# A change to a kernel

A Trainium2 kernel in raw Bass. Each change is traced through the code before it is run; then its result is given, and at the end why.

## The inputs

The reference program's inputs, by name, type and shape:

~~~text
x: float32 [6250, 256]
src: int32 [100000]
dst: int32 [100000]
edge_attr_16: float32 [100000, 16]
edge_attr_4: float32 [100000, 4]
L0_gnn_W_n: float32 [256, 256]
L0_gnn_attn_l: float32 [8, 32, 4]
L0_gnn_attn_r: float32 [8, 32, 4]
L0_gnn_attn_m: float32 [8, 16, 4]
L1_gnn_pW0: float32 [256, 256]
L1_gnn_pb0: float32 [256]
L1_gnn_lW0: float32 [256, 256]
L1_gnn_lb0: float32 [256]
L1_gnn_rW0: float32 [256, 256]
L1_gnn_pW1: float32 [256, 256]
L1_gnn_pb1: float32 [256]
L1_gnn_lW1: float32 [256, 256]
L1_gnn_lb1: float32 [256]
L1_gnn_rW1: float32 [256, 256]
L1_gnn_pW2: float32 [256, 256]
L1_gnn_pb2: float32 [256]
L1_gnn_lW2: float32 [256, 256]
L1_gnn_lb2: float32 [256]
L1_gnn_rW2: float32 [256, 256]
L1_gnn_ln_w: float32 [256]
L1_gnn_ln_b: float32 [256]
~~~

## The kernel

This version passes the check below. Parts that the changes do not touch are left out, as marked.

~~~python
import numpy as np
import concourse.bass as bass
from concourse import mybir
from contextlib import ExitStack
from itertools import count
fp32 = mybir.dt.float32
int32 = mybir.dt.int32
uint8 = mybir.dt.uint8
ALU = mybir.AluOpType
ACT = mybir.ActivationFunctionType
AX = mybir.AxisListType
P = 128
N, E, D = 6250, 100000, 256
HEADS, HD, KINDS, FEATS = 8, 32, 4, 16
LAYERS = 3
BLOCKS = -(-N // P)
# ... lines 17 to 65 left out
ZEROS = 476
ZERO_STORES = 14
# ... lines 68 to 91 left out
class Count:
    def __init__(self, sem, buffers):
        self.sem, self.buffers = sem, buffers
    def done(self, n):
        return self.buffers + n + 1
    def free(self, n):
        return n + 1
# ... lines 99 to 104 left out
        sem = nc.alloc_semaphore(f"{name}_{key}")
# ... lines 106 to 120 left out
def prepare(nc, m, a):
    stack, block, s = phase(nc, "prepare", zeroed=0, iota=0, dv=0, weights=None, left_in=None, right_in=None, edge_weights=None, indices=None, others=None, pairs=None,
                            x0=None, x1=None, x2=None, x3=None, x4=None, x5=None, x6=None, put0=None, put1=None,
                            tr_w=0, wt_done=0, fold=0, folded=0, stats=0, mv=0, sqrt=0, rstd=0, shift=0, h=0, trans=0, ht=0,
                            mm=0, evac=0, sides=0, blank=0, conv=0, flag=0, flag_far=0, odd=0,
# ... lines 126 to 136 left out
    with stack:
        @block.gpsimd
        def _(pool):
# ... lines 140 to 143 left out
            pool.wait_ge(s["zeroed"].sem, 1)
# ... lines 145 to 199 left out
        def _(sp):
            def load(out, in_):
                sp.dma_start(out, in_).then_inc(s["others"], 16)
            def load_rows(g):
                rows = x_g[g:g + 1].rearrange("o p j d -> (o p) j d")
                sp.dma_start(m.root[:, g * GROUP:(g + 1) * GROUP, :], rows).then_inc(s[f"x{g}"], 16)
            def load_layer(l):
                for half, w in ((0, f"L1_gnn_pW{l}"), (1, f"L1_gnn_rW{l}")):
                    load(m.w_pr[:, l, :, half * D:(half + 1) * D], a[w].rearrange("(k p) n -> p k n", p=P))
                for half, w in ((0, f"L1_gnn_pb{l}"), (1, f"L1_gnn_lb{l}")):
                    load(m.bias[:, l, half * D:(half + 1) * D], a[w][None, :].to_broadcast([P, D]))
                load(m.w_l[:, l], a[f"L1_gnn_lW{l}"].rearrange("(k p) n -> p k n", p=P))
            def store(g, first, end):
                at = g * GROUP
                sp.wait_ge(s["evac"].sem, s["evac"].done(at + end - 1))
# ... lines 215 to 234 left out
        def _(act):
            act.wait_ge(s["zeroed"].sem, 1)
# ... lines 237 to 239 left out
            def root_of(g):
# ... lines 241 to 243 left out
                nc.scalar.activation(m.std[:, g, :], m.mv[:, g, :, 1], ACT.Sqrt, bias=m.eps_ln[:, 0:1]).then_inc(s["sqrt"].sem, 1)
            def normed(n):
# ... lines 246 to 248 left out
                nc.scalar.activation(m.root[:, n, :], m.root[:, n, :], ACT.Relu,
                                     bias=m.shift[:, g, j:j + 1], scale=m.rstd[:, g, j:j + 1]).then_inc(s["h"].sem, 1)
            def turned(q):
# ... lines 252 to 254 left out
                nc.scalar.activation(m.node_hT[:, q % 3, 0:pair_cols(q)], m.ps[:, q % 3, 0:pair_cols(q)],
                                     ACT.Copy).then_inc(s["ht"].sem, 1)
            def sides(n):
                act.wait_ge(s["evac"].sem, s["evac"].done(n))
                rows_free(act, n)
                nc.scalar.activation(m.node_rows[:, n // GROUP % 2, n % GROUP, WIDE:ROW + 32], product(n)[:, D:D + 64],
                                     ACT.Copy).then_inc(s["sides"].sem, 1)
# ... lines 262 to 275 left out
        def _(dve):
            def statistics(n):
# ... lines 278 to 280 left out
                nc.vector.bn_stats(m.node_bn[:, g, j, :], m.root[:, n, :]).then_inc(s["stats"].sem, 1)
# ... lines 282 to 291 left out
            def evacuate(n):
# ... lines 293 to 296 left out
                nc.vector.tensor_copy(m.node_rows[:, n // GROUP % 2, n % GROUP, 0:WIDE].rearrange("p (h c) -> p h c", c=HW)[:, :, 0:HD],
                                      product(n)[:, 0:D].rearrange("p (h c) -> p h c", c=HD)).then_inc(s["evac"].sem, 1)
# ... lines 299 to 371 left out
            nc.vector.memset(m.attn_diag[:], 0.0).then_inc(s["zeroed"].sem, 1)
# ... lines 373 to 418 left out
        def _(pe):
            def turn(q):
                if q >= 3:
                    pe.wait_ge(s["ht"].sem, s["ht"].done(q - 3))
                for n in range(2 * q, min(2 * q + 2, BLOCKS)):
                    pe.wait_ge(s["h"].sem, s["h"].done(n))
                    for k in range(2):
                        at = (n % 2 * 2 + k) * P
                        last = nc.tensor.transpose(m.ps[:, q % 3, at:at + P], m.root[:, n, k * P:(k + 1) * P], m.ident[:])
                last.then_inc(s["trans"].sem, 1)
            def multiply(n):
                q, at = divmod(n, 2)
                pe.wait_ge(s["ht"].sem, s["ht"].done(q))
# ... lines 432 to 483 left out
    counted, before = s["counted"].sem, 5 * r - 2 if r else 0
# ... lines 485 to 511 left out
NODE_SEMS = dict(htrans=1, ht=1, proj=1, evac=1, relu=0, put=None, put_free=1)
# ... lines 513 to 530 left out
        last = nc.tensor.transpose(m.ps[:, bank, k * P:(k + 1) * P], rows[:, k * P:(k + 1) * P], m.ident[:])
    return last
def project_transposed(nc, act, m, s, n):
    act.wait_ge(s["htrans"].sem, s["htrans"].done(n))
    act.wait_ge(s["proj"].sem, s["proj"].free(n))
    nc.scalar.activation(m.b_hT[:], m.ps[:, 4, 0:D], ACT.Copy).then_inc(s["ht"].sem, 1)
def project_relu(nc, act, m, s, n):
    act.wait_ge(s["evac"].sem, s["evac"].done(n))
    nc.scalar.activation(m.b_msg[:], m.b_msg[:], ACT.Relu).then_inc(s["relu"].sem, 1)
def project_transpose(nc, pe, m, s, n):
    pe.wait_ge(s["h"].sem, s["h"].done(n))
    pe.wait_ge(s["ht"].sem, s["ht"].free(n))
    transpose_block(nc, m, 4, m.b_h).then_inc(s["htrans"].sem, 1)
def project_multiply(nc, pe, m, s, l, n):
    pe.wait_ge(s["ht"].sem, s["ht"].done(n))
    pe.wait_ge(s["evac"].sem, s["evac"].free(n))
    for k in range(2):
        last = nc.tensor.matmul(m.ps[:, 5, :], m.b_hT[:, k * P:(k + 1) * P], m.w_pr[:, l, k, :], start=(k == 0), stop=(k == 1))
    last.then_inc(s["proj"].sem, 1)
def project_bias(nc, dve, m, s, l, n):
    dve.wait_ge(s["proj"].sem, s["proj"].done(n))
    dve.wait_ge(s["put_free"].sem, s["put_free"].free(n))
    nc.vector.tensor_tensor(m.b_msg[:], m.ps[:, 5, 0:D], m.bias[:, l, 0:D], ALU.add)
    nc.vector.tensor_tensor(of_block(m.root, n), m.ps[:, 5, D:2 * D], m.bias[:, l, D:2 * D], ALU.add).then_inc(s["evac"].sem, 1)
def project_store(sp, m, s, table, n):
    sp.wait_ge(s["relu"].sem, s["relu"].done(n))
    sp.dma_start(block_rows(table, n), m.b_msg[:]).then_inc(s["put"], 16)
# ... lines 558 to 569 left out
def norm_sqrt(nc, act, m, s, n):
    act.wait_ge(s["mv"].sem, s["mv"].done(n))
    nc.scalar.activation(m.b_std[:], m.b_mv[:, 1:2], ACT.Sqrt, bias=m.eps_ln[:, 0:1]).then_inc(s["std"].sem, 1)
def norm_apply(nc, act, m, s, rows, func, n):
    act.wait_ge(s["shift"].sem, s["shift"].done(n))
    act.wait_ge(s["h_free"].sem, s["h_free"].free(n))
    nc.scalar.activation(m.b_h[:], rows, func, bias=m.b_shift[:, 0:1], scale=m.b_rstd[:, 0:1]).then_inc(s["h"].sem, 1)
# ... lines 577 to 590 left out
        last = nc.vector.scalar_tensor_tensor(y, cube, 1.5, y, ALU.add, ALU.mult)
        last.then_inc(newton if i + 2 < NEWTON else s["inv_norm"].sem, 1)
class AttentionNodes:
    sems = dict(NODE_SEMS, **NORM_SEMS, sums=None, floors=0, recips=0, norm=1, x1=1, x1_put=None, x1_free=1, h=1)
    @staticmethod
    def sync(nc, sp, m, a, s):
        def first(n):
            pass
        def second(n):
            if there(n + 1):
                sp.wait_ge(s["x1"].sem, s["x1"].free(n + 1))
                sp.dma_start(m.b_sums[:, 0:SUMC], block_rows(m.sums, n + 1)).then_inc(s["sums"], 16)
                sp.dma_start(m.b_x[:], block_rows(a["x"], n + 1)).then_inc(s["sums"], 16)
            if there(n):
                sp.wait_ge(s["x1"].sem, s["x1"].done(n))
                sp.dma_start(block_rows(m.x1, n), m.b_o[:]).then_inc(s["x1_put"], 16)
# ... lines 607 to 624 left out
    def vector(nc, dve, m, s):
# ... lines 626 to 628 left out
        def second(n):
# ... lines 630 to 638 left out
            nc.vector.reciprocal(m.inv_deg[:, bass.ds(n, 1)], m.b_degree[:])
            nc.vector.reciprocal(m.b_weight[:], m.b_weight[:]).then_inc(s["recips"].sem, 1)
            dve.wait_ge(s["recips"].sem, s["recips"].done(n))
            dve.wait_ge(s["x1_free"].sem, s["x1_free"].free(n))
            dve.wait_ge(s["h"].sem, s["h"].free(n))
            nc.vector.tensor_tensor(m.b_o[:].rearrange("p (h c) -> p h c", c=HD), heads[:, :, 0:HD],
                                    m.b_weight[:, :, None].to_broadcast([P, HEADS, HD]), ALU.mult).then_inc(s["norm"].sem, 1)
            dve.wait_ge(s["norm"].sem, s["norm"].done(n))
            nc.vector.tensor_tensor(m.b_o[:], m.b_o[:], m.b_x[:], ALU.add).then_inc(s["x1"].sem, 1)
            hold(dve, s["x1"].sem, s["x1"].done(n))
            norm_statistics(nc, dve, m, s, m.b_o[:], n)
        return first, second
    @staticmethod
    def scalar(nc, act, m, s):
        def first(n):
            if there(n - 1):
                norm_apply(nc, act, m, dict(s, h_free=s["htrans"]), m.b_o[:], ACT.Relu, n - 1)
# ... lines 656 to 663 left out
class LayerNodes:
# ... lines 665 to 671 left out
    def sync(self, nc, sp, m, a, s):
# ... lines 673 to 681 left out
        def second(n):
            if there(n + 1):
                sp.wait_ge(s["atrans"].sem, s["atrans"].free(n + 1))
# ... lines 685 to 689 left out
    def tensor(self, nc, pe, m, s):
        def first(n):
            if not self.final and there(n - 1):
                project_transpose(nc, pe, m, s, n - 1)
            if there(n):
                pe.wait_ge(s["agg"], 16 * n + 16)
                pe.wait_ge(s["at"].sem, s["at"].free(n))
                transpose_block(nc, m, 0, m.b_sums).then_inc(s["atrans"].sem, 1)
        def second(n):
            if there(n):
                pe.wait_ge(s["at"].sem, s["at"].done(n))
                pe.wait_ge(s["o"].sem, s["o"].free(n))
# ... lines 702 to 708 left out
    def vector(self, nc, dve, m, s):
# ... lines 710 to 712 left out
        def second(n):
            if there(n):
                dve.wait_ge(s["lmm"].sem, s["lmm"].done(n))
                nc.vector.scalar_tensor_tensor(m.b_o[:], m.ps[:, 2, 0:D], m.inv_deg[:, bass.ds(n, 1)], of_block(m.root, n),
# ... lines 717 to 723 left out
            if self.final:
                dve.wait_ge(s["inv_norm"].sem, s["inv_norm"].done(n))
                nc.vector.tensor_scalar(m.b_ey[:], m.b_o[:], m.b_inv_norm[:, 0:1], None, ALU.mult).then_inc(s["y"].sem, 1)
# ... lines 727 to 737 left out
    def scalar(self, nc, act, m, s):
        def first(n):
# ... lines 740 to 743 left out
            if there(n):
                act.wait_ge(s["atrans"].sem, s["atrans"].done(n))
                act.wait_ge(s["lmm"].sem, s["lmm"].free(n))
                nc.scalar.activation(m.b_aT[:], m.ps[:, 0, 0:D], ACT.Copy).then_inc(s["at"].sem, 1)
        def second(n):
            if there(n):
                act.wait_ge(s["o"].sem, s["o"].done(n))
                nc.scalar.activation(m.b_ey[:], m.b_o[:], ACT.Square, accum_out=m.b_norm2[:, 0:1]).then_inc(s["norm2"].sem, 1)
                if not self.final:
                    act.wait_ge(s["inv_norm"].sem, s["inv_norm"].done(n))
                    act.wait_ge(s["htrans"].sem, s["htrans"].free(n))
                    nc.scalar.activation(m.b_h[:], m.b_o[:], ACT.Silu, scale=m.b_inv_norm[:, 0:1]).then_inc(s["h"].sem, 1)
# ... lines 756 to 760 left out
    stack, block, s = phase(nc, name, **nodes.sems)
# ... lines 762 to 807 left out
class Sweep:
    def __init__(self, l):
        self.l, self.final = l, l == LAYERS - 1
        self.chunk0 = l * WORK
        self.slot0 = l * BLOCKS
        self.step0 = l * STEPS
        self.pass0 = l * PASSES
    def block(self, i):
        return ORDER[i]
# ... lines 817 to 825 left out
        for q in range(WORK):
            chunk(q)
        for i in range(BLOCKS - 1, BLOCKS + 2):
            first(i)
            second(i)
def quad_tiles(v):
    q, r = divmod(v % (WORK * DEPTH), DEPTH)
    return chunk_tiles(q)[r::DEPTH]
def lanes_of(q):
    return -(-len(chunk_tiles(q)) // DEPTH)
def landed(v):
    return 16 * sum(len(quad_tiles(x)) for x in range(v % QUADS, v + 1, QUADS))
def ring_pieces(at, cols):
    pieces = []
    while cols > 0:
        some = min(cols, TURNED - at % TURNED)
        pieces.append((at % TURNED, some))
        at, cols = at + some, cols - some
    return pieces
def pair_runs(x):
    first, second = 2 * x % STEPS % BLOCKS, (2 * x + 1) % STEPS % BLOCKS
    return [(0, first, 2)] if second else [(0, first, 1), (1, second, 1)]
def pair_landed(x):
    return 16 * sum(len(pair_runs(y)) for y in range(x % HELD_PAIRS, x + 1, HELD_PAIRS))
def layers(nc, m, a):
    stack, block, s = phase(nc, "layers", rows0=None, rows1=None, rows2=None, rows3=None, rows4=None, rows5=None, rows6=None,
                            rows7=None, rows8=None, rows9=None, placed=0,
                            consts=0, places=None, onehot=0, summed=2, kept=2, flipped=2, merged=1,
                            small0=None, small1=None, pair0=None, pair1=None, pair2=None, pair3=None,
                            cast=0, streamed=0, turned=1,
# ... lines 856 to 862 stand in the diff
        if l:
            for parity in range(2):
                eng.wait_ge(s[f"put{parity}"], 16 * ((BLOCKS * l + 1 - parity) // 2))
    def message_free(eng, u):
        if u >= 2:
            eng.wait_ge(s[f"put{u % 2}"], 16 * (u // 2))
    with stack:
        @block.gpsimd
        def _(pool):
            for w in sweeps:
                table_done(pool, w.l)
                for v in range(w.chunk0 * DEPTH, (w.chunk0 + WORK) * DEPTH):
                    k = v % QUADS
                    if v >= QUADS:
                        pool.wait_ge(s["summed"].sem, s["summed"].done((v - QUADS) // DEPTH))
                    for j, t in enumerate(quad_tiles(v)):
                        pool.indirect_dma_start(m.quad_ring[:, k, j, :], None, m.tables[w.l],
                                                bass.IndirectOffsetOnAxis(ap=m.src[:, t:t + 1], axis=0)).then_inc(s[f"rows{k}"], 16)
        @block.sync
        def _(sp):
            def bunch(g):
                if g >= LAYERS * STEPS // BUNCH:
                    return
                if g >= BUNCHES:
                    sp.wait_ge(s["cast"].sem, s["cast"].done((g - BUNCHES + 1) * BUNCH - 1))
                d = g * BUNCH % STEPS
                j, part = d % BLOCKS, d // BLOCKS
                sp.dma_start(m.a_small[:, g % BUNCHES, :, 0:PASS_COLS[part]],
                             m.adj[j * P:(j + BUNCH) * P, PASS_AT[part]:PASS_AT[part] + PASS_COLS[part]].rearrange("(j p) d -> p j d", p=P)
                             ).then_inc(s[f"small{g % BUNCHES}"], 16)
# ... lines 893 to 903 left out
            def x1_in(w, i):
# ... lines 905 to 908 left out
                else:
                    sp.wait_ge(s["htrans"].sem, s["htrans"].done(w.slot0 - 1))
                sp.dma_start(final_x[i % 2], block_rows(m.x1, w.block(i))).then_inc(s[f"kept{i % 2}"], 16)
            def second(w, i):
                if w.final:
                    if w.there(i - 1):
                        sp.wait_ge(s["out"].sem, s["out"].done(i - 1))
                        sp.dma_start(block_rows(a["out"], w.block(i - 1)), m.l_msg[:, (i - 1) % 2, :]).then_inc(s[f"saved{(i - 1) % 2}"], 16)
                    x1_in(w, i + 1)
                elif w.there(i - 2):
                    u = w.slot0 + i - 2
                    sp.wait_ge(s["relu"].sem, s["relu"].done(u))
                    sp.dma_start(block_rows(m.tables[w.l + 1], w.block(i - 2)), m.l_msg[:, u % 2, :]).then_inc(s[f"put{u % 2}"], 16)
# ... lines 922 to 942 left out
        def _(pe):
            def sweep_step(w, d):
# ... lines 945 to 948 left out
                if j == 0:
                    pe.wait_ge(s["turned"].sem, s["turned"].free(w.pass0 + d // BLOCKS))
                for half in range(2):
                    last = nc.tensor.matmul(m.ps[:, 2 + half, 0:cols], m.m_rows[:, u % HELD_ROWS, half * P:(half + 1) * P], m.a_rows[:, k, 0:cols],
                                            start=(j == 0), stop=(j == BLOCKS - 1))
                last.then_inc(s["streamed"].sem, 1)
            def flip(w, q):
                u, rows = w.chunk0 + q, lanes_of(q) * LANE
                pe.wait_ge(s["kept"].sem, s["kept"].done(u))
                pe.wait_ge(s["placed"].sem, s["placed"].done(u))
                pe.wait_ge(s["merged"].sem, s["merged"].free(u))
                for k in range(2):
                    last = nc.tensor.matmul(m.ps[:, 1, k * VIEW:(k + 1) * VIEW], m.kept_sums[0:rows, u % 2, k * P:(k + 1) * P],
                                            m.lane_put[0:rows, u % 2, :], start=True, stop=True)
                last.then_inc(s["flipped"].sem, 1)
            def turn(w, i):
                if w.final or not w.there(i):
                    return
                u = w.slot0 + i
                pe.wait_ge(s["h"].sem, s["h"].done(u))
                pe.wait_ge(s["ht"].sem, s["ht"].free(u))
                transpose_block(nc, m, 4, m.b_h).then_inc(s["htrans"].sem, 1)
            def combine(w, i, q=None):
                if not w.there(i):
                    return
                n = w.block(i)
                if w.dense(i):
                    pe.wait_ge(s["turned"].sem, s["turned"].done(w.pass0 + part_of(n * P)))
                    at = n * P - PASS_AT[part_of(n * P)]
                    sides = [m.agg_t[:, k, at:at + P] for k in range(2)]
# ... lines 979 to 986 stand in the diff
            def project(w, i):
                if w.final or not w.there(i):
                    return
                u = w.slot0 + i
# ... lines 991 to 997 stand in the diff
                combine(w, i)
                project(w, i - 1)
            for w in sweeps:
                done = 0
                while done < DENSE_EARLY:
                    sweep_step(w, done)
                    done += 1
                def chunk(q):
                    u, i = w.chunk0 + q, w.slot_at(q)
                    def sums(r):
                        v = u * DEPTH + r
                        pe.wait_ge(s[f"rows{v % QUADS}"], landed(v))
                        for j in range(len(quad_tiles(v))):
                            final = r == DEPTH - 1 or j >= len(quad_tiles(v + 1))
                            last = nc.tensor.matmul(m.ps[j * LANE:(j + 1) * LANE, 6 + u % 2, 0:D], m.lane_hot[:, u % 2, j * DEPTH + r, :],
                                                    m.quad_ring[:, v % QUADS, j, :], start=(r == 0), stop=final)
                        if r == DEPTH - 1:
                            last.then_inc(s["summed"].sem, 1)
                    def dense(end):
                        nonlocal done
                        while done < end:
                            sweep_step(w, done)
                            done += 1
                    def node():
                        if i is not None:
                            turn(w, i - 1)
                            dense((done + steps_done(q) + 1) // 2)
                            combine(w, i, q)
                        dense(steps_done(q))
# ... lines 1027 to 1032 left out
                    pe.wait_ge(s["kept"].sem, s["kept"].free(u))
# ... lines 1034 to 1045 left out
        def _(dve):
            def compare(w, q):
                u, tiles = w.chunk0 + q, chunk_tiles(q)
                dve.wait_ge(s["summed"].sem, s["summed"].free(u))
                at = tiles[0] - FIRST_TILE
                nc.vector.tensor_tensor(m.lane_hot[:, u % 2, 0:len(tiles), :], m.iota_row[:, None, 0:LANE].to_broadcast([P, len(tiles), LANE]),
                                        m.dst_at[:, at:at + len(tiles)][:, :, None].to_broadcast([P, len(tiles), LANE]),
                                        ALU.is_equal).then_inc(s["onehot"].sem, 1)
            def put_at(w, q):
                u = w.chunk0 + q
                if u >= 2:
                    dve.wait_ge(s["flipped"].sem, s["flipped"].done(u - 2))
                nc.vector.tensor_scalar(m.lane_put[:, u % 2, :], m.iota_row[:], m.lane_at[:, q:q + 1], None,
                                        ALU.is_equal).then_inc(s["placed"].sem, 1)
            def merge(w, q):
                u, base = w.chunk0 + q, window_base(q)
                again = 2 * MARGIN if q else 0
                fresh = min(window_cols(q), BLOCKS * P - base) - again
                sides = m.ps[:, 1, 0:2 * VIEW].rearrange("p (k n) -> p k n", k=2)
                dve.wait_ge(s["flipped"].sem, s["flipped"].done(u))
                if u:
                    dve.wait_ge(s["merged"].sem, s["merged"].done(u - 1))
                leaving = (base + again + fresh - 1) // P - TURNED // P
                if leaving >= DENSE_BLOCKS:
                    dve.wait_ge(s["lmm"].sem, s["lmm"].done(w.slot0 + ORDER.index(leaving)))
                elif w.l:
                    dve.wait_ge(s["lmm"].sem, s["lmm"].done(w.slot0 - 1))
                done = 0
                for start, cols, add in [(*x, True) for x in ring_pieces(base, again)] + [(*x, False) for x in ring_pieces(base + again, fresh)]:
                    here, new = m.turned_sums[:, :, start:start + cols], sides[:, :, done:done + cols]
                    last = nc.vector.tensor_tensor(here, here, new, ALU.add) if add else nc.vector.tensor_copy(here, new)
                    done += cols
# ... lines 1078 to 1095 stand in the diff
                    return
                dve.wait_ge(s["norm2"].sem, s["norm2"].done(u))
                nc.vector.tensor_scalar(m.b_norm2[:], m.b_norm2[:], NORM_EPS * NORM_EPS, None, ALU.max).then_inc(s["floor"].sem, 1)
                dve.wait_ge(s["floor"].sem, s["floor"].done(u))
                inverse_sqrt(nc, dve, m, s, u)
            def finish(w, i):
                u, x, y = w.slot0 + i, final_x[i % 2], m.l_msg[:, i % 2, :]
                mean, var = m.b_mv[:, 0:1], m.b_mv[:, 1:2]
                dve.wait_ge(s["o"].sem, s["o"].done(u))
                norm_statistics(nc, dve, m, s, m.b_o[:], i)
                dve.wait_ge(s["mv"].sem, s["mv"].done(i))
                nc.vector.scalar_tensor_tensor(m.b_degree[:], mean, mean, var, ALU.mult, ALU.add).then_inc(s["square"].sem, 1)
                dve.wait_ge(s["square"].sem, s["square"].done(i))
                nc.vector.tensor_scalar(m.b_degree[:], m.b_degree[:], float(D), NORM_EPS * NORM_EPS, ALU.mult, ALU.max).then_inc(s["length"].sem, 1)
                dve.wait_ge(s["length"].sem, s["length"].done(i))
                nc.vector.scalar_tensor_tensor(m.b_norm2[:], m.b_degree[:], LN_EPS, var, ALU.mult, ALU.add).then_inc(s["floor"].sem, 1)
                dve.wait_ge(s["floor"].sem, s["floor"].done(u))
                inverse_sqrt(nc, dve, m, s, u)
                dve.wait_ge(s["inv_norm"].sem, s["inv_norm"].done(u))
                nc.vector.scalar_tensor_tensor(m.b_shift[:], mean, -1.0, m.b_inv_norm[:], ALU.mult, ALU.mult).then_inc(s["shift"].sem, 1)
                dve.wait_ge(s[f"kept{i % 2}"], 16 * (i // 2 + 1))
                nc.vector.tensor_tensor(x, x, m.ln_b[:], ALU.add).then_inc(s["biased"].sem, 1)
                dve.wait_ge(s["h"].sem, s["h"].done(u))
                nc.vector.tensor_tensor(y, y, m.ln_w[:], ALU.mult).then_inc(s["scaled"].sem, 1)
                dve.wait_ge(s["scaled"].sem, s["scaled"].done(i))
                dve.wait_ge(s["biased"].sem, s["biased"].done(i))
                nc.vector.tensor_tensor(y, y, x, ALU.add).then_inc(s["out"].sem, 1)
            dve.wait_ge(s["places"], 16)
            for w in sweeps:
                compare(w, 0)
                put_at(w, 0)
                def chunk(q):
                    i = w.slot_at(q)
                    if q + 1 < WORK:
                        compare(w, q + 1)
                    if q:
                        merge(w, q - 1)
                    if q + 1 < WORK:
                        put_at(w, q + 1)
                    if i is not None:
                        first(w, i)
                        second(w, i)
                def late(i):
                    if i == BLOCKS - 1:
                        merge(w, WORK - 1)
                    first(w, i)
                w.walk(chunk, late, lambda i: second(w, i))
        @block.scalar
        def _(act):
            def keep(w, q):
                u = w.chunk0 + q
                act.wait_ge(s["summed"].sem, s["summed"].done(u))
                act.wait_ge(s["flipped"].sem, s["flipped"].free(u))
                rows = lanes_of(q) * LANE
                nc.scalar.activation(m.kept_sums[0:rows, u % 2, :], m.ps[0:rows, 6 + u % 2, 0:D], ACT.Copy).then_inc(s["kept"].sem, 1)
            def first(w, i):
                if w.final:
                    return
# ... lines 1154 to 1161 stand in the diff
                    nc.scalar.activation(m.l_msg[:, u % 2, :], m.l_msg[:, u % 2, :], ACT.Relu).then_inc(s["relu"].sem, 1)
            def second(w, i):
                if not w.there(i):
                    return
                u = w.slot0 + i
                if not w.final:
                    act.wait_ge(s["o"].sem, s["o"].done(u))
                    nc.scalar.activation(m.b_ey[:], m.b_o[:], ACT.Square, accum_out=m.b_norm2[:, 0:1]).then_inc(s["norm2"].sem, 1)
                    act.wait_ge(s["inv_norm"].sem, s["inv_norm"].done(u))
                    act.wait_ge(s["htrans"].sem, s["htrans"].free(u))
                    nc.scalar.activation(m.b_h[:], m.b_o[:], ACT.Silu, scale=m.b_inv_norm[:, 0:1]).then_inc(s["h"].sem, 1)
                    return
                act.wait_ge(s["shift"].sem, s["shift"].done(i))
                if i >= 2:
                    act.wait_ge(s[f"saved{i % 2}"], 16 * (i // 2))
                else:
                    for parity in range(2):
                        act.wait_ge(s[f"put{parity}"], 16 * ((w.slot0 + 1 - parity) // 2))
                nc.scalar.activation(m.l_msg[:, i % 2, :], m.b_o[:], ACT.Identity, bias=m.b_shift[:, 0:1],
                                     scale=m.b_inv_norm[:, 0:1]).then_inc(s["h"].sem, 1)
            def turn(w, part):
                act.wait_ge(s["streamed"].sem, s["streamed"].done(w.step0 + (part + 1) * BLOCKS - 1))
                used = w.slot0 + (ORDER.index(PASS_AT[part] // P - 1) if part else ORDER.index(DENSE_BLOCKS - 1) - BLOCKS)
                if used >= 0:
                    act.wait_ge(s["lmm"].sem, s["lmm"].done(used))
                cols = PASS_COLS[part]
                for k in range(2):
                    last = nc.scalar.activation(m.agg_t[:, k, 0:cols], m.ps[:, 2 + k, 0:cols], ACT.Copy)
                last.then_inc(s["turned"].sem, 1)
            def cast(u):
# ... lines 1192 to 1196 left out
                nc.scalar.activation(m.a_rows[:, u % STREAM, 0:cols], m.a_small[:, g % BUNCHES, j, 0:cols], ACT.Copy).then_inc(s["cast"].sem, 1)
# ... lines 1198 to 1217 left out
def attention(nc, m, a):
    stack, block, s = phase(nc, "attend", rows0=None, rows1=None, rows2=None, rows3=None, rows4=None, rows5=None, rows6=None,
# ... lines 1220 to 1224 left out
                            h=0, x1_put=None, htrans=0, ht=0, proj=0, evac=0, relu=0, put=None,
                            keys=None, zeros=0, zeroed=None, counted=0, built=None)
# ... lines 1227 to 1249 left out
    with stack:
        @block.gpsimd
        def _(pool):
            placed = 0
            for c in range(CHUNKS):
# ... lines 1255 to 1257 left out
                if c >= BUILD_FROM:
                    if not placed:
                        pool.wait_ge(s["counted"].sem, COUNTED + 2)
                        pool.wait_ge(s["zeroed"], 16 * ZERO_STORES)
# ... lines 1262 to 1267 left out
        def _(sp):
# ... lines 1269 to 1298 left out
            def x1_out(n):
                sp.wait_ge(s["x1"].sem, s["x1"].done(n))
                sp.dma_start(block_rows(m.x1, n), m.b_o[:]).then_inc(s["x1_put"], 16)
            def message_out(n):
                sp.wait_ge(s["relu"].sem, s["relu"].done(n))
                sp.dma_start(block_rows(m.tables[0], n), m.b_msg[:]).then_inc(s["put"], 16)
# ... lines 1305 to 1314 left out
            for c in range(steps):
# ... lines 1316 to 1321 left out
                if ZERO_FROM <= c < ZERO_FROM + ZERO_STORES:
                    if c == ZERO_FROM:
                        sp.wait_ge(s["zeros"].sem, 1)
                    pieces = BLOCKS * DENSE // (4 * ZEROS * ZERO_STORES)
                    first = (c - ZERO_FROM) * pieces * 4 * ZEROS
                    sp.dma_start(m.adj.rearrange("(p r) d -> p (r d)", p=P)[:, first:first + pieces * 4 * ZEROS].rearrange("p (k n) -> p k n", k=pieces),
                                 m.zero_rows[:, None, :].to_broadcast([P, pieces, 4 * ZEROS])).then_inc(s["zeroed"], 16)
# ... lines 1329 to 1340 left out
        def _(pe):
# ... lines 1342 to 1373 left out
                pe.wait_ge(s["bwd"].sem, s["bwd"].done(c))
                nc.tensor.transpose(m.ps[:, 1, 512 - cols:512], m.seg_max, m.ident[0:cols, 0:cols]).then_inc(s["mt"].sem, 1)
            def sum_tiles(c, tiles):
                parity, k = c % 2, c % RING
                if tiles[0] == 0:
                    pe.wait_ge(s["denoms"].sem, s["denoms"].done(c))
                    pe.wait_ge(s["weighed"].sem, s["weighed"].done(c))
                    pe.wait_ge(s["onehot"].sem, s["onehot"].done(c))
                    pe.wait_ge(s["kept"].sem, s["kept"].free(c))
                for t in tiles:
                    last = nc.tensor.matmul(m.ps[:, 6 + parity, 0:SUMC], m.one_hot[:, parity, t, :], m.ring[:, k, t, 0:SUMC],
                                            start=(t == 0), stop=(c == 0 and t == TILES - 1))
                if tiles[-1] < TILES - 1:
                    return
                if c:
                    pe.wait_ge(s["kept"].sem, s["kept"].done(c - 1))
                    pe.wait_ge(s["shifted"].sem, s["shifted"].done(c - 1))
                    last = nc.tensor.matmul(m.ps[:, 6 + parity, 0:SUMC], m.shift_mat[:, parity, :], m.sums_out[:, 1 - parity, :],
                                            start=False, stop=True)
                last.then_inc(s["summed"].sem, 1)
            def sum_tile(c, t):
                if 0 <= c < CHUNKS:
                    sum_tiles(c, range(t, t + 1))
            def turn(n):
                pe.wait_ge(s["h"].sem, s["h"].done(n))
                if n:
                    pe.wait_ge(s["ht"].sem, s["ht"].done(n - 1))
                transpose_block(nc, m, 4, m.b_h).then_inc(s["htrans"].sem, 1)
            def project(n):
                pe.wait_ge(s["ht"].sem, s["ht"].done(n))
# ... lines 1404 to 1410 stand in the diff
                if 0 <= c - 2 < CHUNKS:
                    sum_tiles(c - 2, range(HELD, TILES))
                if 0 <= c + 3 < CHUNKS:
                    kinds_of(c + 3)
                kind_tiles(c + 3, range(0, 4))
                if 0 <= c + 1 < CHUNKS:
                    to_heads(c + 1)
                if 0 <= c < CHUNKS:
                    to_edges(c)
                sum_tile(c - 1, 0)
                kind_tiles(c + 3, range(4, 5))
                sum_tile(c - 1, 1)
                kind_tiles(c + 3, range(5, 6))
                sum_tile(c - 1, 2)
                kind_tiles(c + 3, range(6, TILES))
                if 0 <= c + 3 < CHUNKS:
                    left_of(c + 3)
                sum_tile(c - 1, 3)
                sum_tile(c - 1, 4)
                for n in at_step(c, 3):
                    project(n)
                for n in at_step(c, 2):
                    turn(n)
        @block.vector
        def _(dve):
            def score_of(c):
                k = c % EDGES
                at, cols = score_at(c), TILES * HEADS
                kinds4 = m.ps[:, 0, 0:TILES * 32].rearrange("p (t h n) -> p t h n", t=TILES, n=KINDS)
                prod4 = m.kinds.rearrange("p (t h n) -> p t h n", t=TILES, n=KINDS)
# ... lines 1441 to 1483 left out
                                        weights[:, :, :, None].to_broadcast([P, TILES, HEADS, HD]),
                                        ALU.mult).then_inc(s["weighed"].sem, 1)
            def node(n):
                dve.wait_ge(s["sums"], 32 * n + 32)
                heads = m.b_sums[:, 0:WIDE].rearrange("p (h c) -> p h c", c=HW)
                nc.vector.tensor_scalar(m.b_degree[:], m.b_sums[:, WIDE:SUMC], 1.0, None, ALU.max)
                nc.vector.tensor_scalar(m.b_weight[:], heads[:, :, HD], 1.0e-30, None, ALU.max).then_inc(s["floors"].sem, 1)
                dve.wait_ge(s["floors"].sem, s["floors"].done(n))
                nc.vector.reciprocal(m.inv_deg[:, n:n + 1], m.b_degree[:])
                nc.vector.reciprocal(m.b_weight[:], m.b_weight[:]).then_inc(s["recips"].sem, 1)
                dve.wait_ge(s["recips"].sem, s["recips"].done(n))
                if n:
                    dve.wait_ge(s["x1_put"], 16 * n)
                    dve.wait_ge(s["h"].sem, s["h"].done(n - 1))
                nc.vector.tensor_tensor(m.b_o[:].rearrange("p (h c) -> p h c", c=HD), heads[:, :, 0:HD],
                                        m.b_weight[:, :, None].to_broadcast([P, HEADS, HD]), ALU.mult).then_inc(s["norm"].sem, 1)
                dve.wait_ge(s["norm"].sem, s["norm"].done(n))
                nc.vector.tensor_tensor(m.b_o[:], m.b_o[:], m.b_x[:], ALU.add).then_inc(s["x1"].sem, 1)
            def node_norm(n):
                dve.wait_ge(s["x1"].sem, s["x1"].done(n))
                norm_statistics(nc, dve, m, s, m.b_o[:], n)
                dve.wait_ge(s["mv"].sem, s["mv"].done(n))
                nc.vector.tensor_scalar(m.b_norm2[:], m.b_mv[:, 1:2], LN_EPS, None, ALU.add).then_inc(s["var"].sem, 1)
                dve.wait_ge(s["var"].sem, s["var"].done(n))
                inverse_sqrt(nc, dve, m, s, n)
                dve.wait_ge(s["inv_norm"].sem, s["inv_norm"].done(n))
                nc.vector.scalar_tensor_tensor(m.b_shift[:], m.b_mv[:, 0:1], -1.0, m.b_inv_norm[:],
                                               ALU.mult, ALU.mult).then_inc(s["shift"].sem, 1)
            def biased(n):
# ... lines 1513 to 1520 stand in the diff
            dve.wait_ge(s["consts"].sem, 1)
            for c in range(-4, steps):
                if 0 <= c - 1 < CHUNKS:
                    below_max(c - 1)
                if 0 <= c + 2 < CHUNKS:
                    score_of(c + 2)
                if 0 <= c < CHUNKS:
                    run_maxima(c)
                if 0 <= c - 1 < CHUNKS:
                    weigh(c - 1)
                if c >= COUNT_FROM:
                    piece = c - COUNT_FROM
                    if piece < 3 * RUN_PARTS:
                        count_piece(nc, dve, m, s, piece)
                    elif piece == 3 * RUN_PARTS:
                        place_cells(nc, dve, m, s)
                for n in at_step(c, 1):
                    node_norm(n)
# ... lines 1539 to 1546 stand in the diff
        @block.scalar
        def _(act):
            def soften(c):
                act.wait_ge(s["diff"].sem, s["diff"].done(c))
                if c >= 2:
                    act.wait_ge(s["weighed"].sem, s["weighed"].done(c - 2))
                nc.scalar.activation(m.weights[:, c % 2], m.diff, ACT.Exp, scale=1.0 / 3.0).then_inc(s["expd"].sem, 1)
                nc.scalar.activation(ring_heads[c % RING][:, :, :, HD], m.diff.rearrange("p (t h) -> p t h", h=HEADS), ACT.Exp,
                                     scale=1.0 / 3.0).then_inc(s["denoms"].sem, 1)
            def other_side(c):
                act.wait_ge(s[f"ends{c % ENDS}"], 16 * (c // ENDS + 1))
                if c:
                    act.wait_ge(s["right"].sem, s["right"].done(c - 1))
                nc.scalar.activation(m.one_hotT, m.dst_bc[:, c % ENDS, :], ACT.Abs, bias=m.window_p[:, c:c + 1],
                                     scale=-1.0).then_inc(s["distance"].sem, 1)
                act.wait_ge(s["distance"].sem, s["distance"].done(c))
                nc.scalar.activation(m.one_hotT, m.one_hotT, ACT.Relu, bias=1.0, scale=-1.0).then_inc(s["oht"].sem, 1)
            def own_side(c):
                if c >= 2:
                    act.wait_ge(s["summed"].sem, s["summed"].done(c - 2))
                for t in range(TILES):
                    at = c * TILES + t
                    last = nc.scalar.activation(m.one_hot[:, c % 2, t, :], m.iota_row[:, 0:P], ACT.Abs,
                                                bias=m.dst_rel[:, at:at + 1], scale=-1.0)
                last.then_inc(s["apart"].sem, 1)
                act.wait_ge(s["apart"].sem, s["apart"].done(c))
                nc.scalar.activation(m.one_hot[:, c % 2], m.one_hot[:, c % 2], ACT.Relu, bias=1.0, scale=-1.0).then_inc(s["onehot"].sem, 1)
            def keep(c):
                act.wait_ge(s["summed"].sem, s["summed"].done(c))
                if c >= 2:
                    act.wait_ge(s[f"store{c % 2}"], 16 * (c // 2))
                nc.scalar.activation(m.sums_out[:, c % 2, :], m.ps[:, 6 + c % 2, 0:SUMC], ACT.Copy).then_inc(s["kept"].sem, 1)
            def normed(n):
                act.wait_ge(s["shift"].sem, s["shift"].done(n))
                if n:
                    act.wait_ge(s["htrans"].sem, s["htrans"].done(n - 1))
                nc.scalar.activation(m.b_h[:], m.b_o[:], ACT.Relu, bias=m.b_shift[:, 0:1],
# ... lines 1584 to 1592 stand in the diff
            for c in range(-4, steps):
                if 0 <= c - 1 < CHUNKS:
                    soften(c - 1)
                if 0 <= c - 2 < CHUNKS:
                    keep(c - 2)
                for n in at_step(c, 3):
                    turned(n)
                if 0 <= c < CHUNKS:
                    own_side(c)
                if 0 <= c + 4 < CHUNKS:
                    other_side(c + 4)
                for n in at_step(c, 1):
                    normed(n)
                for n in at_step(c, 4):
                    positive(n)
def any_tile(nc, m, a, name, cols, table, into, attend):
    stack, block, s = phase(nc, name, edges=None, edges_free=1, index=0, got=None, scores=0, sT=0, sTc=0, rowmax=0,
                            same=0, first=0, uniq=0, work=0, ready=0, put=None, summed=0, merged=0, expd=0)
    weigh = attend == "sum"
    tiles = CHUNKS * TILES
    with stack:
        @block.sync
        def _(sp):
            with sp.Fori(0, tiles) as t:
                sp.wait_ge(s["edges_free"].sem, s["edges_free"].free(t))
                sp.dma_start(m.g_dst_bc, m.dst_tiles[bass.ds(t, 1)].to_broadcast([P, P])).then_inc(s["edges"], 16)
                sp.dma_start(m.g_featT, a["feat_tiles"][bass.ds(t, 1)].rearrange("o f e -> (o f) e")).then_inc(s["edges"], 16)
                sp.dma_start(m.g_mask, a["mask_tiles"][bass.ds(t, 1)].rearrange("o p n -> (o p) n")).then_inc(s["edges"], 16)
        @block.gpsimd
        def _(pool):
# ... lines 1623 to 1725 left out
    stack, block, s = phase(nc, "dests", loaded=None)
# ... lines 1727 to 1732 left out
    stack, block, s = phase(nc, "fill", filled=0, stored=None)
# ... lines 1734 to 1743 left out
def build(nc, a):
# ... lines 1745 to 1760 left out
    with ExitStack() as ctx:
# ... lines 1762 to 1775 left out
        m.w_pr = sb("w_pr", [P, LAYERS, 2, 2 * D])
        m.w_l = sb("w_l", [P, LAYERS, 2, D])
        m.bias = sb("bias", [P, LAYERS, 2 * D])
# ... lines 1779 to 1788 left out
        m.inv_deg = sb("inv_deg", [P, BLOCKS])
        m.root = sb("root", [P, BLOCKS, D])
# ... lines 1791 to 1795 left out
        root = m.root[:].rearrange("p b c -> p (b c)")
# ... lines 1797 to 1801 left out
        m.same = part(root, RUN_PART * SWEEP)
        m.later, m.earlier, m.some = part(root, OWN), part(root, OWN), part(root, OWN)
        m.zero_floats = root[:, BLOCKS * D - ZEROS:]
        m.zero_rows = m.zero_floats.bitcast(uint8)
        assert at[0] <= BLOCKS * D - ZEROS
# ... lines 1807 to 1812 left out
        m.b_o = sb("block_o", [P, D])
        m.b_h = sb("block_h", [P, D])
        m.b_hT = sb("block_hT", [P, D])
        m.b_aT = sb("block_aT", [P, D])
        m.b_ey = sb("block_ey", [P, D])
        m.b_msg = sb("block_msg", [P, D])
# ... lines 1819 to 1893 left out
        m.l_msg = part(work, 2 * D).rearrange("p (k n) -> p k n", k=2)
# ... lines 1895 to 1902 left out
        m.g_scores = root[:, 0:CHUNKS * TILES * HEADS].rearrange("p (t h) -> p t h", h=HEADS)
# ... lines 1904 to 1914 left out
        m.ps = ctx.enter_context(nc.psum_tensor("ps", [P, 8, 512], fp32))
# ... lines 1916 to 1979 left out
~~~

## The check

Each version is built for the chip and then run in the instruction-level simulator with its race detector on. The run must end, and the outputs must be finite and agree with the reference within bounds. A version can fail by a data race, a semaphore race, a deadlock, NaN or inf, wrong values, a read of memory that it has not written, or a refusal by the build. The simulator fills memory that was never written with NaN and refuses most reads of bytes that still belong to an earlier tile.

## Change 1, to the kernel above

~~~diff
--- before.py
+++ after.py
@@ -856,7 +856,7 @@
                             lmm=1, o=1, norm2=0, floor=0, newton=0, inv_norm=0, h=1,
                             htrans=1, ht=1, proj=1, evac=1, relu=0, put0=None, put1=None,
                             stats=0, mv=0, square=0, length=0, shift=0, kept0=None, kept1=None, biased=0, scaled=0, out=1,
-                            saved0=None, saved1=None)
+                            own=0, rooted=0, saved0=None, saved1=None)
     sweeps = [Sweep(l) for l in range(LAYERS)]
     final_x = [m.b_x[:], m.b_h[:]]
     def table_done(eng, l):
@@ -979,8 +979,12 @@
                 else:
                     at = n * P % TURNED
                     sides = [m.turned_sums[:, k, at:at + P] for k in range(2)]
+                pe.wait_ge(s["o"].sem, s["o"].free(w.slot0 + i))
+                for k in range(2):
+                    last = nc.tensor.matmul(m.ps[:, 0, D:2 * D], m.root[:, n, k * P:(k + 1) * P], m.w_pr[:, w.l, k, D:2 * D],
+                                            start=(k == 0), stop=(k == 1))
+                last.then_inc(s["own"].sem, 1)
                 pe.wait_ge(s["merged"].sem, s["merged"].done(w.chunk0 + (q - 1 if q is not None else WORK - 1)))
-                pe.wait_ge(s["o"].sem, s["o"].free(w.slot0 + i))
                 for k in range(2):
                     last = nc.tensor.matmul(m.ps[:, 0, 0:D], sides[k], m.w_l[:, w.l, k, :], start=(k == 0), stop=(k == 1))
                 last.then_inc(s["lmm"].sem, 1)
@@ -991,7 +995,7 @@
                 pe.wait_ge(s["ht"].sem, s["ht"].done(u))
                 pe.wait_ge(s["evac"].sem, s["evac"].free(u))
                 for k in range(2):
-                    last = nc.tensor.matmul(m.ps[:, 5, :], m.b_hT[:, k * P:(k + 1) * P], m.w_pr[:, w.l + 1, k, :],
+                    last = nc.tensor.matmul(m.ps[:, 5, 0:D], m.root[:, w.block(i), k * P:(k + 1) * P], m.w_pr[:, w.l + 1, k, 0:D],
                                             start=(k == 0), stop=(k == 1))
                 last.then_inc(s["proj"].sem, 1)
             def second(w, i):
@@ -1078,18 +1082,20 @@
                 last.then_inc(s["merged"].sem, 1)
             def first(w, i):
                 if not w.final and w.there(i - 2):
-                    u, n = w.slot0 + i - 2, w.block(i - 2)
+                    u = w.slot0 + i - 2
                     dve.wait_ge(s["proj"].sem, s["proj"].done(u))
                     message_free(dve, u)
-                    nc.vector.tensor_tensor(m.l_msg[:, u % 2, :], m.ps[:, 5, 0:D], m.bias[:, w.l + 1, 0:D], ALU.add)
-                    nc.vector.tensor_tensor(m.root[:, n, :], m.ps[:, 5, D:2 * D], m.bias[:, w.l + 1, D:2 * D],
+                    nc.vector.tensor_tensor(m.l_msg[:, u % 2, :], m.ps[:, 5, 0:D], m.bias[:, w.l + 1, 0:D],
                                             ALU.add).then_inc(s["evac"].sem, 1)
             def second(w, i):
                 if not w.there(i):
                     return
                 u, n = w.slot0 + i, w.block(i)
+                dve.wait_ge(s["own"].sem, s["own"].done(u))
+                nc.vector.tensor_tensor(m.b_o[:], m.ps[:, 0, D:2 * D], m.bias[:, w.l, D:2 * D], ALU.add).then_inc(s["rooted"].sem, 1)
                 dve.wait_ge(s["lmm"].sem, s["lmm"].done(u))
-                nc.vector.scalar_tensor_tensor(m.b_o[:], m.ps[:, 0, 0:D], m.inv_deg[:, n:n + 1], m.root[:, n, :],
+                dve.wait_ge(s["rooted"].sem, s["rooted"].done(u))
+                nc.vector.scalar_tensor_tensor(m.b_o[:], m.ps[:, 0, 0:D], m.inv_deg[:, n:n + 1], m.b_o[:],
                                                ALU.mult, ALU.add).then_inc(s["o"].sem, 1)
                 if w.final:
                     finish(w, i)
@@ -1154,8 +1160,7 @@
                 if w.there(i - 1):
                     u = w.slot0 + i - 1
                     act.wait_ge(s["htrans"].sem, s["htrans"].done(u))
-                    act.wait_ge(s["proj"].sem, s["proj"].free(u))
-                    nc.scalar.activation(m.b_hT[:], m.ps[:, 4, 0:D], ACT.Copy).then_inc(s["ht"].sem, 1)
+                    nc.scalar.activation(m.root[:, w.block(i - 1), :], m.ps[:, 4, 0:D], ACT.Copy).then_inc(s["ht"].sem, 1)
                 if w.there(i - 2):
                     u = w.slot0 + i - 2
                     act.wait_ge(s["evac"].sem, s["evac"].done(u))
@@ -1404,7 +1409,7 @@
                 if n:
                     pe.wait_ge(s["evac"].sem, s["evac"].done(n - 1))
                 for k in range(2):
-                    last = nc.tensor.matmul(m.ps[:, 5, :], m.b_hT[:, k * P:(k + 1) * P], m.w_pr[:, 0, k, :],
+                    last = nc.tensor.matmul(m.ps[:, 5, 0:D], m.root[:, n, k * P:(k + 1) * P], m.w_pr[:, 0, k, 0:D],
                                             start=(k == 0), stop=(k == 1))
                 last.then_inc(s["proj"].sem, 1)
             for c in range(-4, steps):
@@ -1513,8 +1518,7 @@
                 dve.wait_ge(s["proj"].sem, s["proj"].done(n))
                 if n:
                     dve.wait_ge(s["put"], 16 * n)
-                nc.vector.tensor_tensor(m.b_msg[:], m.ps[:, 5, 0:D], m.bias[:, 0, 0:D], ALU.add)
-                nc.vector.tensor_tensor(m.root[:, n, :], m.ps[:, 5, D:2 * D], m.bias[:, 0, D:2 * D], ALU.add).then_inc(s["evac"].sem, 1)
+                nc.vector.tensor_tensor(m.b_msg[:], m.ps[:, 5, 0:D], m.bias[:, 0, 0:D], ALU.add).then_inc(s["evac"].sem, 1)
             nc.vector.memset(m.score, 0.0)
             nc.vector.memset(m.zero_floats, 0.0).then_inc(s["zeros"].sem, 1)
             nc.vector.tensor_copy(m.step_att, m.step[:]).then_inc(s["consts"].sem, 1)
@@ -1539,8 +1543,6 @@
                 for n in at_step(c, 0):
                     node(n)
                 for n in at_step(c, 4):
-                    if n == BLOCKS - -(-ZEROS // D):
-                        dve.wait_ge(s["zeroed"], 16 * ZERO_STORES)
                     biased(n)
                 if 0 < c < CHUNKS:
                     shifting(c)
@@ -1584,9 +1586,9 @@
                                      scale=m.b_inv_norm[:, 0:1]).then_inc(s["h"].sem, 1)
             def turned(n):
                 act.wait_ge(s["htrans"].sem, s["htrans"].done(n))
-                if n:
-                    act.wait_ge(s["proj"].sem, s["proj"].done(n - 1))
-                nc.scalar.activation(m.b_hT[:], m.ps[:, 4, 0:D], ACT.Copy).then_inc(s["ht"].sem, 1)
+                if n == BLOCKS - -(-ZEROS // D):
+                    act.wait_ge(s["zeroed"], 16 * ZERO_STORES)
+                nc.scalar.activation(m.root[:, n, :], m.ps[:, 4, 0:D], ACT.Copy).then_inc(s["ht"].sem, 1)
             def positive(n):
                 act.wait_ge(s["evac"].sem, s["evac"].done(n))
                 nc.scalar.activation(m.b_msg[:], m.b_msg[:], ACT.Relu).then_inc(s["relu"].sem, 1)
~~~

### Trace

1. The hunks, in order.
 - `phase` in layers: new semaphores `own=0`, `rooted=0`.
 - PE `combine`: the wait on `o` moves up. New matmuls write `m.ps[:, 0, D:2 * D]` from `m.root` and `m.w_pr`, then increment `own`. The old product still writes `m.ps[:, 0, 0:D]`.
 - PE `project`: reads `m.root[:, w.block(i), ...]` and writes only `m.ps[:, 5, 0:D]`.
 - DVE `first`: the write of `m.root` is gone, and `evac` moves to the message add.
 - DVE `second`: a new add reads bank 0, columns 256..511, into `m.b_o` and increments `rooted`. The fused op then reads columns 0..255 and `m.b_o`.
 - ACT `first`: the copy of bank 4 goes to `m.root[:, w.block(i - 1), :]`, and the wait on `proj` is gone.
 - attend PE `project`, DVE `biased`, ACT `turned`: the same move for layer 0. The `zeroed` guard moves from DVE to ACT.

2. Counts. `done(n)` is buffers + n + 1 and `free(n)` is n + 1. With `own=0`, `own.done(0)` is 1, `own.done(24)` is 25, and the last slot of layer 2 (u = 146) gives 147. One increment is made per `combine`, and one wait per DVE `second`. `rooted` counts the same way. `o=1` means `o.free(0)` = 1 passes at once and `o.free(24)` = 25 needs 24 completions. No value goes out of step.

3. Operand legality. The matmul writes fp32 columns 256..511 of bank 0, bytes 1024..2047, within one bank. Stationary is [128, 128] and moving [128, 256], both SBUF. The DVE add has one PSUM and one SBUF tensor input, both starting at partition 0. The fused op has `m.ps` as its only PSUM tensor, and its in-place `m.b_o` uses identical addresses. Legal throughout.

4. Does `m.root` hold transposed h in the needed layout? `transpose_block` puts half k at columns k*128..k*128+127 of bank 4, and ACT copies 256 columns. The slice `m.root[:, n, k * P:(k + 1) * P]` is the old `m.b_hT` slice. The product with `w_pr[..., D:2 * D]` plus `bias[..., D:2 * D]` is the old root term. The layer index also fits: project at layer l used `w_pr[:, w.l + 1]`, and combine in the next sweep uses `w.l`. Values agree.

5. Is `m.root[n]` overwritten while the own matmul reads it? In layer l, ACT writes block(i - 1) after `htrans.done(u)`. That transpose follows `h(u)`, which follows `o(u)`, and the fused op waits `lmm.done(u)`, later than `own(u)` on PE. The read is over. For the next layer, PE `project` waited `ht.done(u)` for every non-final slot before the next sweep's `combine`. That chain covers the read after write.

6. Removed `proj` waits on ACT. They guarded the single `m.b_hT`. Consecutive blocks now have separate slots, so project(n - 1) may still read `root[n - 1]` while ACT writes `root[n]`. Bank 4 is guarded by `pe.wait_ge(s["ht"].sem, s["ht"].free(u))` and, in attend, by `ht.done(n - 1)`. Nothing else hung on these waits in the printed lines.

7. Is `m.b_o` still being read when the early add writes it? For slot u the add waits `own.done(u)`. In `node()`, PE runs `turn(w, i - 1)` before `combine(w, i, q)`, and turn waits `h.done(u - 1)`: the Silu, the last reader of `m.b_o` for u - 1. In the final layer turn returns early, but DVE `finish` waits `h.done(u)` before leaving the previous slot. At the sweep change, slot 48 was turned in PE's tail before the next sweep began. Covered.

8. Same-engine read after write: the fused op reads `m.b_o` right after the add, and `dve.wait_ge(s["rooted"].sem, s["rooted"].done(u))` orders it.

9. Bank 0, reuse across slots. PE waits `o.free(w.slot0 + i)` before the own matmul, so both DVE reads of slot u - 1 are done: the fused op completes after `rooted(u - 1)`. This edge holds.

10. Bank 0 within a slot. PE issues the own pair, increments `own`, waits `merged`, then issues the matmuls into `m.ps[:, 0, 0:D]`. DVE waits `own.done(u)` and reads `m.ps[:, 0, D:2 * D]`. Does anything place that read before the lmm matmuls, or after them? The only PE wait between is `merged.done(w.chunk0 + q - 1)`. On DVE, `chunk(q)` runs `merge(w, q - 1)` before `second(w, i)`, so that increment is made before the add is issued and cannot stand for its completion. PE does not wait on `rooted`. In the other direction the add waits only on `own`, because the `lmm.done(u)` wait comes after it.

11. A concrete case: layer 0, i = 0, u = 0. DVE finishes merge(q - 1), then reaches `own` >= 1. PE's second own matmul completes and raises `own` to 1. PE finds `merged` satisfied and streams 2 x 256 fp32 columns into bank 0, columns 0..255, all four quadrants. DVE starts reading columns 256..511 of the same bank and quadrants. The column sets are disjoint, but the Trainium skill's PSUM page says that a TensorE write and a VectorE read in one bank and quadrant collide even at disjoint columns, and asks for a semaphore guard by bank. The middle slot u = 24 and the last u = 146 have the same missing edge; in the tail `merged` refers to WORK - 1, merged in `late(BLOCKS - 1)` before its `second`.

12. Could the start flag also spoil the own sum? `start=(k == 0)` of lmm clears bits of the whole bank, not data, and the own group has already finished both matmuls. The values stay, so this gives no wrong number.

13. The attend phase. `m.same`, `m.later`, `m.earlier`, `m.some` alias `root`. Writes to `root[n]` move from DVE in `biased(n)` at step 4 to ACT in `turned(n)` at step 3. Were the counting scratch uses on DVE over by then? The chain to turned(n) passes `shift(n)` from DVE `node_norm(n)`; `COUNT_FROM`, `at_step` and the scratch code are left out, so this stays undecided. The zero rows are decided: ceil(476/256) = 2, so at n = 47 ACT waits `zeroed` >= 16 * 14 before writing the first block that overlaps them. DVE's message add no longer touches `root`.

14. Deadlock check. PE own needs `o(u - 1)` only. DVE add needs `own(u)`. PE lmm needs `merged(q - 1)`, issued by DVE before `second`. No cycle appears.

15. Weighing. Arithmetic, counts and buffer lifetimes hold; the alias order in attend cannot be settled from the printed lines. The fault that follows from printed lines is bank 0: the DVE read after `own` and the PE write of `lmm` have no order either way, in every slot of every layer. The forecast is a race reported as a PSUM bank conflict between VectorE and TensorE, at the first combine of the layers phase; an earlier alias race in attend would fall in the same class.

Verdict before the run: it fails with a data race (chance of passing: 12 in 100).

### Result

The version failed with a data race.

~~~text
PsumBankConflict: PSUM bank conflict (core 0): DVE READ(ps) and the earlier PE WRITE(ps) both use PSUM bank 0, partitions 0-31, and nothing orders them: the earlier instruction is PE instruction #2847 and engine DVE is only synchronized with PE instructions through #2845.
Prior Instruction I-27290 :  PE Matmult out=[dt.float32@ps_set:[[4096, 128], [1, 256]]] in=[dt.float32@w_l_set+256:[[1536, 128], [1, 256]], dt.float32@attention_work_set+4512:[[5966, 128], [1, 128]]] start_tensor_calc=False stop_tensor_calc=True tile_size=(128, 128) tile_position=(0, 0)  update:S[layers2_lmm]++1
Current Instruction I-35134 : DVE TensorTensor wait:S[layers2_own]>=1 out=[dt.float32@block_o_set:[[256, 128], [1, 256]]] in=[dt.float32@ps_set+256:[[4096, 128], [1, 256]], dt.float32@bias_set+256:[[1536, 128], [1, 256]]] op=AluOpType.add  update:S[layers2_rooted]++1
~~~

## Trying a fix

Steps 10 and 11 found it: PE #2847, reading `w_l_set+256`, is the second `lmm` matmul, while the DVE add waits only `layers2_own` and is synchronized through #2845. The add must run after bank 0's last write; moving the printed `lmm.done(u)` wait above it supplies that without a new PE wait.

~~~diff
--- before.py
+++ after.py
@@ -1093,6 +1093,6 @@
                 u, n = w.slot0 + i, w.block(i)
                 dve.wait_ge(s["own"].sem, s["own"].done(u))
+                dve.wait_ge(s["lmm"].sem, s["lmm"].done(u))
                 nc.vector.tensor_tensor(m.b_o[:], m.ps[:, 0, D:2 * D], m.bias[:, w.l, D:2 * D], ALU.add).then_inc(s["rooted"].sem, 1)
-                dve.wait_ge(s["lmm"].sem, s["lmm"].done(u))
                 dve.wait_ge(s["rooted"].sem, s["rooted"].done(u))
                 nc.vector.scalar_tensor_tensor(m.b_o[:], m.ps[:, 0, 0:D], m.inv_deg[:, n:n + 1], m.b_o[:],
~~~

Both PE groups of slot u now finish before DVE touches bank 0, and the next own group waits for `o` of slot u, after both DVE reads. No count changes, and DVE already had to pass this `lmm` wait, so no cycle is added. The own values survive the second start flag. The remaining risk is a later fault hidden by the first one, such as a reuse of `m.root` resting on left-out lines. Chance of passing: 86 in 100.

The patched version passed the check.

The pass confirms that the moved `lmm.done(u)` wait orders the bank 0 accesses; it shows nothing of a chip, where the patched version was not run. The cure is real and gives up starting the add before `lmm`. The `own` wait is now implied by it. "The add must run after bank 0's last write" is too strong: a PE wait on `rooted` before the `lmm` matmuls would order the pair the other way.

## Why change 1 failed

The rule is in the Trainium skill's PSUM page: guard PSUM by bank and quadrant, not by address. By that page a TensorE write meeting a VectorE read there raises `PSUM_COLLISION`, and the read mostly returns wrong data even at disjoint columns. Results on a chip would be at risk whenever the two overlap in time (not run). Before the change bank 0 held one product per slot, read after `lmm.done(u)` and rewritten after `o.free`.

The trace in hindsight. Step 10 decided it and step 11 named the exact pair. Step 14 is too strong in saying that PE's `own` matmuls need `o(u - 1)` only: `combine` first waits `turned` for a dense block, and in `node()` `turn(w, i - 1)` first waits `h` and `ht` in the layers that are not final. The patched version keeps those waits and ends, so the step's finding of no deadlock stands. Recounted: 49 blocks, so the last slot is 2 * 49 + 48 = 146 and its `own` target 147; ceil(476/256) = 2 gives n = 47; 16 * 14 = 224.

Step 13 left the scratch aliases of `root` open because the counting code is not printed. The patched version keeps those attend lines, and the simulator reports no race there. Step 7's "slot 48 was turned in PE's tail" leans on left-out PE calls; the printed `project`, which waits `ht.done(u)`, supports it.

To carry over. When a semaphore is added so that VectorE can read one half of a PSUM bank early, check whether TensorE goes on to write the other half before that read is waited for. Accesses by any two of TensorE, VectorE and ScalarE to one bank and quadrant need an order, reads included and at disjoint columns too.
